# A change to a kernel

A Trainium2 kernel in raw Bass. Each change is traced through the code before it is run; then its result is given, and at the end why.

## The inputs

The reference program's inputs, by name, type and shape:

~~~text
x: float32 [32, 56, 256]
ctx_2048: float32 [32, 1500, 256]
mask_BxS2_bf1: bool [32, 1500]
mask_Bx1xSxS2_ff0: float32 [32, 1, 56, 1500]
L0_xattn_ln1_w: float32 [256]
L0_xattn_ln1_b: float32 [256]
L0_xattn_q_w: float32 [256, 256]
L0_xattn_q_b: float32 [256]
L0_xattn_k_w: float32 [256, 256]
L0_xattn_k_b: float32 [256]
L0_xattn_v_w: float32 [256, 256]
L0_xattn_v_b: float32 [256]
L0_xattn_cproj_w: float32 [256, 256]
L0_xattn_cproj_b: float32 [256]
L0_xattn_ln2_w: float32 [256]
L0_xattn_ln2_b: float32 [256]
L0_xattn_fc_w: float32 [256, 1024]
L0_xattn_fc_b: float32 [1024]
L0_xattn_proj_w: float32 [1024, 256]
L0_xattn_proj_b: float32 [256]
L1_xattn_Wq: float32 [256, 256]
L1_xattn_bq: float32 [256]
L1_xattn_Wk: float32 [256, 64]
L1_xattn_bk: float32 [64]
L1_xattn_Wv: float32 [256, 64]
L1_xattn_bv: float32 [64]
L1_xattn_Wo: float32 [256, 256]
L1_xattn_bo: float32 [256]
L1_xattn_gamma: float32 [256]
L1_xattn_beta: float32 [256]
~~~

## The kernel

This version passes the check below. Parts that the changes do not touch are left out, as marked.

~~~python
from contextlib import ExitStack
import numpy as np
import concourse.bass as bass
from concourse import mybir
F32 = mybir.dt.float32
BF16 = mybir.dt.bfloat16
U8 = mybir.dt.uint8
ALU = mybir.AluOpType
ACT = mybir.ActivationFunctionType
AX = mybir.AxisListType
B, LQ, D, LK = 32, 56, 256, 1500
TOK = B * LQ
KT = D // 128
KP = 128
NKT = -(-LK // KP)
LKP = NKT * KP
NCH, CH = 3, 500
HU = 8
COLS = HU * LQ
SLOTS = NKT
INNER = 4 * D
# ... lines 22 to 28 stand in the diff
CHUNK = 4 * SUB
NCHUNK = TOK // CHUNK
class Layer:
    def __init__(self, n, heads, kv_heads, eps):
        self.n, self.heads, self.kv, self.eps = n, heads, kv_heads, eps
        self.hd = D // heads
        self.ub = heads // HU
        self.upi = 2 * self.ub
        self.nu = B * self.ub
        self.hk = HU * kv_heads // heads
        self.m_row = 97 if n == 0 else 104
        self.kvd = kv_heads * self.hd
        self.second = 64 if n == 0 else LQ
        self.krows = min(128, self.kvd)
        self.scale = float(self.hd) ** -0.5
        if n == 0:
# ... lines 45 to 50 stand in the diff
L1 = Layer(1, 32, 8, 1e-6)
def wait(eng, sem, n, apart=False):
    if not isinstance(n, int):
        eng.wait_ge(sem, n)
        if apart:
            eng.nop(nofuse=True)
    elif n > 0:
# ... lines 58 to 68 stand in the diff
        def sb(name, shape, dt):
            return ctx.enter_context(nc.sbuf_tensor(P + name, shape, dt))
        def pb(name, shape, dt=F32):
            return ctx.enter_context(nc.psum_tensor(P + name, shape, dt))
        def sem(name):
            return ctx.enter_context(nc.semaphore(P + name))
        stack_k = [sb(f"stack_k{i}", [128, HK, LKP], BF16) for i in range(4)]
        stack_q = [sb(f"stack_q{i}", [128, HU, LQ], BF16) for i in range(4)]
        ctxt = [sb(f"ctxt{i}", [128, KT, LK], F32) for i in range(2)]
        k32 = [sb(f"k32_{i}", [128, 4 * KP if first else LK], F32) for i in range(2)]
        k_rest = sb("k_rest", [128, 4 * KP if first else LK], F32)
# ... lines 80 to 86 stand in the diff
        identb = sb("identb", [128, 128], BF16)
        pair_max = [sb(f"pair_max{i}", [128, 4, NCH], F32) for i in range(2)]
        row_max = sb("row_max", [128, 4], F32)
        max_rest = sb("max_rest", [128, 4], F32)
        neg_parts = [sb(f"neg_parts{i}", [128, 4, 3], BF16) for i in range(2)]
        neg_rows = [sb(f"neg_rows{i}", [3, HU, LQ], BF16) for i in range(2)]
        if not first:
            v_t = [sb(f"v_t{i}", [128, LKP], F32) for i in range(2)]
        if first:
            kmask_sb = [sb(f"kmask{i}", [128, LK], U8) for i in range(2)]
            bias_row = [sb(f"bias_row{i}", [1, LK], BF16) for i in range(2)]
        else:
            mask_f = sb("mask_f", [128, LK], F32)
            mask_rest = sb("mask_rest", [128, LK], F32)
            mask_p = [sb(f"mask_p{i}", [128, LK], BF16) for i in range(2)]
            mask_p2 = [sb(f"mask_p2_{i}", [128, LK], BF16) for i in range(2)]
            mask_01 = [sb(f"mask_01_{i}", [128, LK], F32) for i in range(2)]
            stack_m = [sb(f"stack_m{i}", [128, LKP], BF16) for i in range(2)]
# ... lines 105 to 107 left out
        pv = [pb(f"pv{i}", [128, 512]) for i in range(2)]
# ... lines 109 to 116 left out
        s_ot = [sem(f"o_t_stored{i}") for i in range(2)]
        s_scored = sem("exp_tile_scored")
        s_exp = sem("exp_done")
        s_pv = sem("probs_used")
        s_otc = sem("o_t_copied")
# ... lines 122 to 133 left out
        else:
            s_mf = sem("mask_loaded")
            s_ms = sem("mask_steps")
            s_m01 = sem("mask_01_done")
            s_m2 = sem("mask_p2_done")
            s_stm = sem("stack_m_loaded")
        def is_in(i, v, total=NU, per=UPI):
            return not isinstance(i, int) or 0 <= per * i + v < total
# ... lines 142 to 180 left out
        loads = [(w_sb[:, :, 0, :], wk.rearrange("(k p) n -> p k n", p=128)),
# ... lines 182 to 184 left out
        for s in range(4):
            loads.append((stack_k[s][128 - k_const.shape[0]:, :, 0:LK],
                          k_const.unsqueeze(1).to_broadcast([k_const.shape[0], HK, LK])))
            loads.append((stack_q[s][CR:, :, :], q_const.rearrange("p (h q) -> p h q", h=HU)))
        if not first:
            loads.append((i2[:], i2_d[:]))
        MEMSETS = 11 if first else 18
        KSTEPS = 4 * NCH
        def ready(eng):
            eng.wait_ge(s_const, 16 * len(loads))
# ... lines 195 to 197 left out
        def _(sp):
            for dst, src in loads:
                sp.dma_start(dst, src).then_inc(s_const, 16)
            ready(sp)
            def load_ctx(n, x):
                sp.dma_start(ctxt[x][:], ctx_t[n].rearrange("(k p) s -> p k s", p=128)).then_inc(s_ctx[x], 16)
                if first:
                    sp.dma_start(kmask_sb[x][:], kmask[n].rearrange("(o s) -> o s", o=1).to_broadcast([128, LK])
                                 ).then_inc(s_ctx[x], 16)
            load_ctx(0, 0)
# ... lines 208 to 225 stand in the diff
                        sp.dma_start(stack_q[w % 4][M:M + 3, :, :], neg_rows[w % 2][:]).then_inc(s_neg[w % 2], 16)
                    if is_in(i, v + 3):
                        w = v + 3
                        s = w % 4
                        wb = w // UB
                        wait(sp, s_scored, SLOTS * (UPI * i + w - 3), apart=True)
                        if first:
                            wait(sp, s_kstore[w % 2], 16 * (q(i, w, 2) + 1), apart=True)
                            wait(sp, s_bias, 2 * i + wb + 1, apart=True)
                            sp.dma_start(stack_k[s][96:97, :, 0:LK],
                                         bias_row[wb % 2][:].unsqueeze(1).to_broadcast([1, HK, LK])
                                         ).then_inc(s_stack[s], 16)
                            src_k = key_dram[w % 4]
                        else:
                            wait(sp, s_kstore[wb % 2], 16 * (i + wb // 2 + 1), apart=True)
                            wait(sp, s_m2, 2 * i + wb + 1, apart=True)
                            sp.dma_start(stack_k[s][CR:CR + LQ, :, 0:LK],
                                         mask_p2[wb % 2][0:LQ, :].unsqueeze(1).to_broadcast([LQ, HK, LK])
                                         ).then_inc(s_stack[s], 16)
                            src_k = key_dram[wb % 2, (w % UB) * HK * HD:(w % UB + 1) * HK * HD]
                        src_k = src_k.rearrange("(d h) p n -> d p h n", d=HD)
                        col = (2 * i + wb) * LQ
                        for r in range(6):
                            sp.dma_start(stack_k[s][r * HD:(r + 1) * HD, :, 0:LK],
                                         src_k[:, K_PART[r]]).then_inc(s_stack[s], 16)
                        sp.dma_start(stack_q[s][0:CR, :, :],
# ... lines 252 to 257 stand in the diff
                            wait(sp, s_vd, NKT * (n - 1), apart=True)
                        else:
                            wait(sp, s_kd, NCH * (n - 1), apart=True)
                            wait(sp, s_vt, NCH * (n - 1), apart=True)
                        load_ctx(n, (b + 1) % 2)
                    if first and is_in(i, v + 4):
                        w = v + 4
                        wait(sp, s_kp, KSTEPS * (UPI * i + w + 1), apart=True)
# ... lines 266 to 268 left out
            for p in range(2):
                sp.wait_ge(s_ot[p], 16 * (NU // 2))
        @block.gpsimd
        def _(pool):
            for x in range(2):
                nc.gpsimd.memset(v_sb[x][:], 1.0).then_inc(s_init, 1)
            for x in range(4):
                nc.gpsimd.memset(stack_k[x][:, :, LK:LKP], 0.0).then_inc(s_init, 1)
            if not first:
                for t in (mask_f, mask_01[0], mask_01[1]):
                    nc.gpsimd.memset(t[:], 0.0).then_inc(s_init, 1)
                for x in range(2):
                    nc.gpsimd.memset(stack_m[x][:], 0.0).then_inc(s_init, 1)
                    nc.gpsimd.memset(v_t[x][:, LK:LKP], 0.0).then_inc(s_init, 1)
            ready(pool)
            def split_keys(i, w, x, n, slot, free):
                rows = ly.krows
# ... lines 286 to 298 left out
            def body(i):
                for v in range(UPI):
# ... lines 301 to 304 left out
                    if first:
                        if v % UB == 0:
                            wait(pool, s_ctx[b % 2], 32 * (i + b // 2 + 2), apart=True)
                            wait(pool, s_stack[(v + 1) % 4], stack_count(i, v + 1), apart=True)
                            nc.gpsimd.tensor_scalar(bias_row[b % 2][:], kmask_sb[b % 2][0:1, :], -1.0, BIG,
                                                    ALU.add, ALU.mult).then_inc(s_bias, 1)
                    elif v % UB == 0:
                        wait(pool, s_mf, 32 * (n + 1), apart=True)
                        wait(pool, s_stm, 32 * n, apart=True)
                        wait(pool, s_ms, 4 * n, apart=True)
                        nc.gpsimd.tensor_scalar(mask_f[:], mask_f[:], -BIG, None, ALU.max).then_inc(s_ms, 1)
                        wait(pool, s_ms, 4 * n + 1, apart=True)
                        nc.gpsimd.tensor_copy(mask_p[0][:], mask_f[:]).then_inc(s_ms, 1)
                        wait(pool, s_ms, 4 * n + 2, apart=True)
                        nc.gpsimd.tensor_tensor(mask_rest[:], mask_f[:], mask_p[0][:], ALU.subtract).then_inc(s_ms, 1)
                        wait(pool, s_ms, 4 * n + 3, apart=True)
                        nc.gpsimd.tensor_copy(mask_p[1][:], mask_rest[:]).then_inc(s_ms, 1)
                    elif v % UB == 1:
                        wait(pool, s_ms, 4 * n + 4, apart=True)
                        wait(pool, s_stack[(v + 2) % 4], stack_count(i, v + 2), apart=True)
                        nc.gpsimd.tensor_tensor(mask_p2[b % 2][:], mask_rest[:], mask_p[1][:],
                                                ALU.subtract).then_inc(s_m2, 1)
                    elif v % UB == 2:
# ... lines 328 to 330 left out
                    else:
                        wait(pool, s_m2, n + 1, apart=True)
                        wait(pool, s_mxd, SLOTS * UB * (n - 1), apart=True)
                        nc.gpsimd.tensor_tensor(mask_01[b % 2][:], mask_f[:], mask_p2[b % 2][:],
                                                ALU.subtract).then_inc(s_m01, 1)
            iterations(pool, body)
        @block.scalar
        def _(act):
            def drain_o(i, v):
                p = v % 2
# ... lines 341 to 350 stand in the diff
                if kind == "V":
                    nc.scalar.copy(v_sb[(b + 1) % 2][0:keys_in(n), n, :, 0:HD],
                                   pj[0:keys_in(n), 0:ly.kvd].rearrange("p (h d) -> p h d", d=HD)).then_inc(s_vd, 1)
                elif kind == "T":
                    nc.scalar.copy(v_sb[(b + 1) % 2][0:KP, 4 * n:4 * n + 4, :, 0:HD],
                                   pj[0:KP, 0:4 * ly.kvd].rearrange("p (t h d) -> p t h d", h=ly.kv, d=HD)).then_inc(s_vd, 1)
                else:
                    nc.scalar.copy(v_t[b % 2][64:128, chunk(n)], pj[64:128, 0:chunk_len(n)]).then_inc(s_vt, 1)
            def body(i):
                k = 0
                for v in range(UPI):
                    for slot in range(SLOTS):
                        if is_in(i, v):
                            t = SLOTS * (UPI * i + v) + slot
                            act.wait_ge(s_scored, t + 1)
                            wait(act, s_pv, t + 1 - NPR)
                            n = SLOTS * v + slot
                            nc.scalar.activation(probs[n % NPR][0:KP, :], ex[n % 2][0:KP, 0:COLS],
                                                 ACT.Exp).then_inc(s_exp, 1)
                        if slot == 2 and is_in(i, v) and is_in(i, v - 1):
# ... lines 371 to 376 left out
            drain_o(NI - 1, UPI - 1)
        @block.vector
        def _(dve):
            for x in range(2):
                nc.vector.memset(pv[x][:], 0.0).then_inc(s_init, 1)
# ... lines 382 to 384 left out
            nc.vector.tensor_copy(identb[:], ident[:]).then_inc(s_identb, 1)
            def bank_event(i, v, kind, n, k):
                b = v // UB
                wait(dve, s_pjf, pj_base(i) + k + 1)
                if kind == "K":
                    if first:
# ... lines 391 to 395 left out
                        nc.vector.scalar_tensor_tensor(
                            out=key, in0=pj[:, 0:chunk_len(n)], scalar=bk_sb[:, w % UB:w % UB + 1],
                            in1=kmask_sb[b % 2][:, chunk(n)], op0=ALU.add, op1=ALU.mult).then_inc(s_kd, 1)
                        wait(dve, s_kd, NCH * (UPI * i + w) + n + 1)
# ... lines 400 to 412 left out
                else:
                    wait(dve, s_neg[(v + 1) % 2], 16 * q(i, v + 1, 2))
                    nc.vector.tensor_copy(
                        neg_rows[(v + 1) % 2][:].rearrange("p (a h) q -> p a h q", h=2),
                        pj[0:3, :].rearrange("p (a c) -> p a c", a=4)[:, :, 0:2 * ly.second].rearrange(
                            "p a (h q) -> p a h q", h=2)[:, :, :, 0:LQ]).then_inc(s_ng, 1)
            def body(i):
                k = 0
                for v in range(UPI):
                    for slot in range(SLOTS):
                        if is_in(i, v + 2):
# ... lines 424 to 426 left out
                            bank = mx[(SLOTS * w + slot) % NMX]
                            dst = pair_max[w % 2][:, pair, c:c + 1]
                            wait(dve, s_mxs, t + 1, apart=not first)
                            if first:
                                nc.vector.tensor_reduce(dst, bank[:, 0:CH], AX.X, ALU.max).then_inc(s_mxd, 1)
                            else:
                                wb = w // UB
                                if slot == 0 and w % UB == 0:
                                    wait(dve, s_m01, 2 * i + wb + 1, apart=True)
# ... lines 436 to 443 left out
                    if is_in(i, v + 2):
# ... lines 445 to 447 left out
                        wait(dve, s_mxd, SLOTS * (UPI * i + w + 1))
                        nc.vector.tensor_reduce(row_max[:], pair_max[w % 2][:], AX.X, ALU.max).then_inc(s_rm, 1)
                        wait(dve, s_rm, g + 1)
                        wait(dve, s_ng, UPI * i + w - 1)
                        nc.vector.tensor_scalar(parts[:, :, 0], row_max[:], -1.0, None, ALU.mult).then_inc(s_rm, 1)
                        wait(dve, s_rm, g + 2)
                        nc.vector.scalar_tensor_tensor(out=max_rest[:], in0=row_max[:], scalar=-1.0, in1=parts[:, :, 0],
                                                       op0=ALU.mult, op1=ALU.subtract).then_inc(s_rm, 1)
# ... lines 456 to 462 left out
        def _(pe):
            ready(pe)
            pe.wait_ge(s_identb, 1)
            def exp_scores(i, v, slot):
                s, b = v % 4, v // UB
                k = SLOTS * v + slot
                bank = ex[k % 2]
                keys = slice(slot * KP, (slot + 1) * KP)
                if slot == 0:
                    wait(pe, s_neg[v % 2], 16 * (q(i, v, 2) + 1))
                    if not first and v % UB == 0:
                        wait(pe, s_stm, 32 * (2 * i + b + 1))
                wait(pe, s_exp, SLOTS * (UPI * i + v) + slot - 1)
                if first:
                    for h in range(HU):
                        mm = nc.tensor.matmul(bank[0:KP, h * LQ:(h + 1) * LQ], stack_k[s][:, h, keys],
                                              stack_q[s][:, h, :], start=True, stop=True, skip_group_check=True)
                else:
                    nc.tensor.matmul(bank[0:KP, 0:COLS], stack_m[b % 2][:, keys], i2[:], start=True, stop=False,
                                     skip_group_check=True)
                    for g in range(HK):
                        n = HU // HK
                        mm = nc.tensor.matmul(bank[0:KP, g * n * LQ:(g + 1) * n * LQ], stack_k[s][:, g, keys],
                                              stack_q[s][:, g * n:(g + 1) * n, :], start=False, stop=True,
                                              skip_group_check=True)
                mm.then_inc(s_scored, 1)
            def max_scores(i, w, slot):
# ... lines 490 to 493 left out
                wait(pe, s_mxd, SLOTS * (UPI * i + w) + slot + 1 - NMX)
                bank = mx[(SLOTS * w + slot) % NMX]
                keys = slice(c * CH, (c + 1) * CH)
                if first:
                    for h in range(2):
                        head = 2 * pair + h
                        mm = nc.tensor.matmul(bank[64 * h:64 * h + LQ, 0:CH], stack_q[s][:, head, :],
                                              stack_k[s][:, head, keys], start=True, stop=True,
                                              skip_group_check=True)
                else:
                    mm = nc.tensor.matmul(bank[0:2 * LQ, 0:CH], stack_q[s][:, 2 * pair:2 * pair + 2, :],
                                          stack_k[s][:, pair // 2, keys], start=True, stop=True)
                mm.then_inc(s_mxs, 1)
            def use_probs(i, v, slot):
                b = v // UB
                k = SLOTS * v + slot
                p = probs[k % NPR]
                bank = pv[v % 2]
                pe.wait_ge(s_exp, SLOTS * (UPI * i + v) + slot + 1)
                if slot == 0:
                    wait(pe, s_otc, UPI * i + v - 1)
# ... lines 515 to 529 stand in the diff
                    v, kind, n = all_events(i)[k - 1]
                elif isinstance(i, int) and i < 0:
                    return
                else:
                    v, kind, n = all_events(i - 1 if isinstance(i, int) else i)[-1]
                    v -= UPI
                b = v // UB
                if kind in "VT":
                    wait(pe, s_vd, ly.v_copies * (2 * i + b + 1) + n + 1)
                elif kind == "K":
                    if not first:
                        wait(pe, s_vt, NCH * (2 * i + b + 2) + n + 1)
                    wait(pe, s_kd, NCH * (UPI * i + v + 4 if first else 2 * i + b + 2) + n + 1)
                else:
                    wait(pe, s_ng, UPI * i + v + 2)
            def bank_event(i, v, kind, n, k):
                b = v // UB
                proj_free(i, k)
                if kind == "V":
                    for kt in range(KT):
                        mm = nc.tensor.matmul(pj[0:keys_in(n), 0:ly.kvd],
                                              ctxt[(b + 1) % 2][:, kt, n * KP:n * KP + keys_in(n)],
                                              w_sb[:, kt, 1, :], start=(kt == 0), stop=(kt == KT - 1))
                    mm.then_inc(s_pjf, 1)
                elif kind == "K":
                    if n == 0 and (not first or v % UB == 0):
                        pe.wait_ge(s_ctx[b % 2], (32 if first else 16) * (i + b // 2 + 2))
                    m = (v % UB) * 128 if first else 0
                    for kt in range(KT):
                        mm = nc.tensor.matmul(pj[:, 0:chunk_len(n)],
                                              w_sb[:, kt].rearrange("p a n -> p (a n)")[:, m:m + 128],
                                              ctxt[b % 2][:, kt, chunk(n)],
                                              start=(kt == 0), stop=(kt == KT - 1))
                    mm.then_inc(s_pjf, 1)
                elif kind == "T":
                    wait(pe, s_vt, NCH * (2 * i + b + 1) + n + 1, apart=True)
                    for t in range(4):
                        at = (4 * n + t) * KP
                        mm = nc.tensor.transpose(pj[0:KP, t * ly.kvd:(t + 1) * ly.kvd],
                                                 v_t[(b + 1) % 2][64:128, at:at + KP], ident[64:128, 64:128])
                    mm.then_inc(s_pjf, 1)
                else:
                    wait(pe, s_np, UPI * i + v + 2)
                    for pair in range(4):
                        mm = nc.tensor.matmul(pj[0:3, pair * 128:(pair + 1) * 128], neg_parts[(v + 1) % 2][:, pair, :],
                                              identb[:], start=True, stop=True, skip_group_check=True)
                    mm.then_inc(s_pjf, 1)
            def body(i):
                k = 0
                for v in range(UPI):
                    for slot in range(SLOTS):
                        if is_in(i, v):
# ... lines 582 to 596 stand in the diff
    def begin(self, i):
        self.i, self.n = i, 0
    def link(self, ins, apart=False):
        ins.then_inc(self.sem, 1)
        self.n += 1
        wait(self.eng, self.sem, self.i * self.per + self.n, apart)
    def end(self):
        assert self.n == self.per, self.n
def row(v, n):
    return v.rearrange("(o n) -> o n", o=1).to_broadcast([128, n])
def row_stats(nc, link, x, eps, stats, aggr, inv_var):
    for s in range(4):
        link(nc.vector.bn_stats(stats[0:SUB, s, :], x[0:SUB, s, :]), apart=True)
        link(nc.vector.bn_aggr(aggr[0:SUB, s, :], stats[0:SUB, s, :]))
    link(nc.vector.tensor_scalar(inv_var[0:SUB, :], aggr[0:SUB, :, 1], eps, None, ALU.add))
    link(nc.vector.reciprocal(inv_var[0:SUB, :], inv_var[0:SUB, :]))
def normalize(nc, link, out, x, aggr, rstd):
    for s in range(4):
        link(nc.vector.tensor_scalar(out[0:SUB, s, :], x[0:SUB, s, :], aggr[0:SUB, s, 0:1], rstd[0:SUB, s:s + 1],
                                     ALU.subtract, ALU.mult))
def transpose_rows(nc, banks, x, ident):
    for kt in range(KT):
        for s in range(4):
            mm = nc.tensor.transpose(banks[kt][:, s * SUB:(s + 1) * SUB], x[0:SUB, s, kt * 128:(kt + 1) * 128],
                                     ident[0:SUB, 0:SUB])
    return mm
def project_queries(nc, banks, w, x_t):
    for m in range(2):
        for kt in range(KT):
            mm = nc.tensor.matmul(banks[m][:, 0:CHUNK], w[:, kt, m * 128:(m + 1) * 128], x_t[:, kt, :],
# ... lines 627 to 635 left out
def store_queries(sp, ly, q_stack, parts, i, s_out):
    rows = HU * ly.hd
    tiles = q_stack.rearrange("(m e) c h t -> e m c h t", e=128 // rows)
    for r in range(6):
        for e in range(128 // rows):
            dst = tiles[e, :, r * ly.hd:(r + 1) * ly.hd, :, bass.ds(i * CHUNK, CHUNK)]
            sp.dma_start(dst.rearrange("m d h t -> (d h) m t"),
                         parts[e * rows:(e + 1) * rows, Q_PART[r], :, :]).then_inc(s_out, 16)
def first_queries(nc, x, ln_w, ln_b, wq, bq, ident_d, q_stack):
    with ExitStack() as ctx:
        def sb(name, shape, dt=F32):
            return ctx.enter_context(nc.sbuf_tensor("q_" + name, shape, dt))
        def sem(name):
            return ctx.enter_context(nc.semaphore("q_" + name))
# ... lines 650 to 654 left out
        w, lw, lb, b, ident = (sb("w", [128, KT, D]), sb("lw", [128, 2]), sb("lb", [128, 2]), sb("b", [128, 2]),
                               sb("ident", [128, 128]))
# ... lines 657 to 661 left out
        s_xn, s_tp, s_xt, s_qp, s_q, s_dve = (sem("x_normed"), sem("x_transposed"), sem("x_t_done"),
                                              sem("queries_projected"), sem("queries_split"), sem("dve_steps"))
        loads = [(w[:], wq.rearrange("(k p) n -> p k n", p=128)), (lw[:], ln_w[:]), (lb[:], ln_b[:]),
# ... lines 665 to 667 left out
        def _(sp):
            for dst, src in loads:
                sp.dma_start(dst, src).then_inc(s_w, 16)
            with sp.Fori(0, NCHUNK) as i:
                sp.dma_start(x_sb[0:SUB], x[bass.ds(i * CHUNK, CHUNK), :].rearrange("(s p) d -> p s d", p=SUB)).then_inc(s_x, 16)
# ... lines 673 to 681 left out
        def _(dve):
            chain = Chain(dve, s_dve, 22)
            dve.wait_ge(s_w, 16 * len(loads))
            with dve.Fori(0, NCHUNK) as i:
# ... lines 686 to 692 left out
                dve.wait_ge(s_tp, i + 1)
# ... lines 694 to 703 left out
        def _(pe):
            pe.wait_ge(s_w, 16 * len(loads))
            with pe.Fori(0, NCHUNK) as i:
                pe.wait_ge(s_xn, i + 1)
                transpose_rows(nc, t_banks, xn, ident).then_inc(s_tp, 1)
                pe.wait_ge(s_xt, i + 1)
                project_queries(nc, q_banks, w, x_t).then_inc(s_qp, 1)
def middle(nc, x, o_t, bv, wc, bc, ln_w, ln_b, wf, bf, wp, bp, wq1, bq1, ident_d, hidden_d, q_stack):
    H, HD = L0.heads, L0.hd
    G = H // 4
    MF = INNER // 128
    with ExitStack() as ctx:
        def sb(name, shape, dt=F32):
            return ctx.enter_context(nc.sbuf_tensor("m_" + name, shape, dt))
        def sem(name):
            return ctx.enter_context(nc.semaphore("m_" + name))
        x_sb = sb("x", [128, 4, D])
        ot_sb = sb("ot", [128, G, CHUNK])
        inv = sb("inv", [128, 4, H])
        bv_sb = sb("bv", [128, KT])
        o_sb = sb("o", [128, 4, D])
# ... lines 725 to 733 left out
        lw, lb, bf_sb, bq_sb, ident = (sb("lw", [128, 2]), sb("lb", [128, 2]), sb("bf", [128, MF]), sb("bq", [128, 2]),
                                       sb("ident", [128, 128]))
        q32, rest = sb("q32", [128, 2, CHUNK]), sb("rest", [128, 2, CHUNK])
        parts = sb("parts", [128, 3, 2, CHUNK], BF16)
        bank = [ctx.enter_context(nc.psum_tensor(f"m_b{i}", [128, 512], F32)) for i in range(8)]
        s_w, s_in, s_out = sem("weights_loaded"), sem("inputs_loaded"), sem("outputs_stored")
        s_pe = sem("pe_stages")
        s_on, s_ot, s_yn, s_yt, s_x1, s_x1t, s_q, s_dve = (
# ... lines 742 to 744 left out
        loads = [(wc_sb[:], wc.rearrange("(k p) n -> p k n", p=128)), (wf_sb[:], wf.rearrange("(k p) n -> p k n", p=128)),
# ... lines 746 to 750 left out
        def _(sp):
            for dst, src in loads:
                sp.dma_start(dst, src).then_inc(s_w, 16)
            with sp.Fori(0, NCHUNK) as i:
                sp.dma_start(ot_sb[:], o_t[:, :, bass.ds(i * CHUNK, CHUNK)]).then_inc(s_in, 16)
                sp.dma_start(x_sb[0:SUB], x[bass.ds(i * CHUNK, CHUNK), :].rearrange("(s p) d -> p s d", p=SUB)).then_inc(s_in, 16)
# ... lines 757 to 763 left out
        def _(act):
            act.wait_ge(s_w, 16 * len(loads))
# ... lines 766 to 773 left out
        def _(dve):
            chain = Chain(dve, s_dve, 50)
            dve.wait_ge(s_w, 16 * len(loads))
            with dve.Fori(0, NCHUNK) as i:
# ... lines 778 to 786 left out
                dve.sem_inc(s_on, 1)
# ... lines 788 to 793 left out
                dve.sem_inc(s_ot, 1)
# ... lines 795 to 825 left out
        def _(pe):
            pe.wait_ge(s_w, 16 * len(loads))
            with pe.Fori(0, NCHUNK) as i:
                pe.wait_ge(s_in, 32 * i + 32)
                for s in range(4):
                    for g in range(G):
                        mm = nc.tensor.transpose(bank[s][0:SUB, g * 128:(g + 1) * 128],
                                                 ot_sb[:, g, s * SUB:(s + 1) * SUB], ident[:])
                mm.then_inc(s_pe, 1)
                pe.wait_ge(s_on, i + 1)
                transpose_rows(nc, bank[4:6], o_sb, ident).then_inc(s_pe, 1)
                pe.wait_ge(s_ot, i + 1)
                for s in range(4):
                    for kt in range(KT):
                        mm = nc.tensor.matmul(bank[6 + s // 2][0:SUB, (s % 2) * D:(s % 2 + 1) * D],
                                              t_sb[:, kt, s * SUB:(s + 1) * SUB], wc_sb[:, kt, :],
                                              start=(kt == 0), stop=(kt == KT - 1))
                mm.then_inc(s_pe, 1)
                pe.wait_ge(s_yn, i + 1)
                transpose_rows(nc, bank[4:6], yn, ident).then_inc(s_pe, 1)
                pe.wait_ge(s_yt, i + 1)
                for m in range(MF):
                    if m >= 4:
                        pe.wait_ge(s_gelu, i * MF + m - 3)
                    for kt in range(KT):
                        mm = nc.tensor.matmul(bank[m % 4][:, 0:CHUNK], wf_sb[:, kt, m * 128:(m + 1) * 128],
                                              t_sb[:, kt, :], start=(kt == 0), stop=(kt == KT - 1))
                    mm.then_inc(s_fc, 1)
                pe.wait_ge(s_gelu, i * MF + MF)
                for s in range(4):
                    for m in range(MF):
                        mm = nc.tensor.matmul(bank[6 + s // 2][0:SUB, (s % 2) * D:(s % 2 + 1) * D],
                                              act_t[:, m, s * SUB:(s + 1) * SUB], wp_sb[:, m, :],
                                              start=(m == 0), stop=(m == MF - 1))
                mm.then_inc(s_pe, 1)
                pe.wait_ge(s_x1, i + 1)
# ... lines 862 to 870 stand in the diff
        def sem(name):
            return ctx.enter_context(nc.semaphore("l_" + name))
        x_sb = sb("x", [128, 4, D])
        ot_sb = sb("ot", [128, G, CHUNK])
        inv = sb("inv", [128, 4, H])
        bv_sb = sb("bv", [128, KT])
        o_sb = sb("o", [128, 4, D])
        t_sb = sb("t", [128, KT, CHUNK])
        hid, yn = sb("hid", [128, 4, D]), sb("yn", [128, 4, D])
        stats, aggr = sb("stats", [128, 4, 6]), sb("aggr", [128, 4, 2])
        inv_var, rstd = sb("inv_var", [128, 4]), sb("rstd", [128, 4])
        s_var, s_rstd = sem("variances_done"), sem("rstd_done")
        wo_sb, bo_sb, ga_sb, be_sb, ident = (sb("wo", [128, KT, D]), sb("bo", [128, D]), sb("ga", [128, D]),
                                             sb("be", [128, D]), sb("ident", [128, 128]))
        bank = [ctx.enter_context(nc.psum_tensor(f"l_b{i}", [128, 512], F32)) for i in range(8)]
        s_w, s_in, s_out = sem("weights_loaded"), sem("inputs_loaded"), sem("outputs_stored")
# ... lines 887 to 893 stand in the diff
        def _(sp):
            for dst, src in loads:
                sp.dma_start(dst, src).then_inc(s_w, 16)
            with sp.Fori(0, NCHUNK) as i:
                sp.dma_start(ot_sb[:], o_t[:, :, bass.ds(i * CHUNK, CHUNK)]).then_inc(s_in, 16)
                sp.dma_start(x_sb[0:SUB], hidden_d[bass.ds(i * CHUNK, CHUNK), :].rearrange("(s p) d -> p s d", p=SUB)).then_inc(s_in, 16)
                wait(sp, s_y, i + 1, apart=True)
                sp.dma_start(out_d[bass.ds(i * CHUNK, CHUNK), :].rearrange("(s p) d -> p s d", p=SUB),
                             yn[0:SUB]).then_inc(s_out, 16)
            sp.wait_ge(s_out, 16 * NCHUNK)
        @block.scalar
        def _(act):
            with act.Fori(0, NCHUNK) as i:
                act.wait_ge(s_var, i + 1)
# ... lines 908 to 928 stand in the diff
                    chain.link(nc.vector.tensor_scalar(t_sb[:, kt, :], bank[4 + kt][:, 0:CHUNK], bv_sb[:, kt:kt + 1],
                                                       None, ALU.add))
                dve.sem_inc(s_ot, 1)
                for s in range(4):
                    chain.link(nc.vector.tensor_tensor(x_sb[0:SUB, s, :], x_sb[0:SUB, s, :], bo_sb[0:SUB, :], ALU.add))
                dve.wait_ge(s_pe, 2 * i + 2)
                for s in range(4):
                    src = bank[6 + s // 2][0:SUB, (s % 2) * D:(s % 2 + 1) * D]
                    chain.link(nc.vector.tensor_tensor(hid[0:SUB, s, :], src, x_sb[0:SUB, s, :], ALU.add))
                row_stats(nc, chain.link, hid, L1.eps, stats, aggr, inv_var)
                dve.sem_inc(s_var, 1)
                dve.wait_ge(s_rstd, i + 1)
                normalize(nc, chain.link, yn, hid, aggr, rstd)
                for s in range(4):
                    chain.link(nc.vector.tensor_tensor(yn[0:SUB, s, :], yn[0:SUB, s, :], ga_sb[0:SUB, :], ALU.mult))
                for s in range(4):
                    chain.link(nc.vector.tensor_tensor(yn[0:SUB, s, :], yn[0:SUB, s, :], be_sb[0:SUB, :], ALU.add))
                dve.sem_inc(s_y, 1)
                dve.wait_ge(s_out, 16 * i + 16)
                chain.end()
        @block.tensor
        def _(pe):
            pe.wait_ge(s_w, 16 * len(loads))
# ... lines 952 to 962 stand in the diff
                pe.wait_ge(s_ot, i + 1)
                for s in range(4):
                    for kt in range(KT):
                        mm = nc.tensor.matmul(bank[6 + s // 2][0:SUB, (s % 2) * D:(s % 2 + 1) * D],
                                              t_sb[:, kt, s * SUB:(s + 1) * SUB], wo_sb[:, kt, :],
                                              start=(kt == 0), stop=(kt == KT - 1))
                mm.then_inc(s_pe, 1)
def build(nc, a, out):
    def scratch(name, shape, dt=F32):
        return nc.dram_tensor(name, shape, dt, kind="Internal").ap()
# ... lines 973 to 979 stand in the diff
    attention(nc, L0, q0, a["ctx_t"], a["kmask"], None, a[w0 + "k_w"], a[w0 + "k_b"], a[w0 + "v_w"],
              a["k_const0"], a["q_const0"], a["i2"], a["ident"], keys0, o_t0)
    middle(nc, a["x"], o_t0, a[w0 + "v_b"], a[w0 + "cproj_w"], a[w0 + "cproj_b"], a[w0 + "ln2_w"], a[w0 + "ln2_b"], a[w0 + "fc_w"],
# ... lines 983 to 989 stand in the diff
    v = v.reshape(v.shape[:-1] + (units, heads, hd))
    return np.ascontiguousarray(np.swapaxes(v, -1, -2).reshape(v.shape[:-3] + (-1,)))
def layouts(inputs, bf16):
    a = {n: np.ascontiguousarray(v) for n, v in inputs.items() if n.startswith("L")}
    for ly, q_names, k_names in ((L0, ("L0_xattn_q_w", "L0_xattn_q_b"), ("L0_xattn_k_w", "L0_xattn_k_b")),
                                 (L1, ("L1_xattn_Wq", "L1_xattn_bq"), ("L1_xattn_Wk", "L1_xattn_bk"))):
        for n in q_names:
            a[n] = by_unit(a[n], ly.ub, HU, ly.hd)
        for n in k_names:
            a[n] = by_unit(a[n], ly.ub, ly.hk, ly.hd)
    for n in COLUMNS:
        v = a[n].reshape(-1)
        a[n] = np.ascontiguousarray(v.reshape(-1, min(128, v.size)).T)
    bv = np.ascontiguousarray(inputs["L1_xattn_bv"]).reshape(L1.kv, 1, L1.hd)
    a["bv_heads1"] = np.ascontiguousarray(
        np.broadcast_to(bv, (L1.kv, L1.heads // L1.kv, L1.hd)).reshape(KT, 128).T)
    a["x"] = np.ascontiguousarray(inputs["x"]).reshape(TOK, D)
    a["ctx_t"] = np.ascontiguousarray(np.asarray(inputs["ctx_2048"]).transpose(0, 2, 1))
# ... lines 1008 to 1013 stand in the diff
    k1 = np.zeros((24, LK))
    k1[0:3] = 1
    q0 = np.zeros((32, COLS))
    q0[0] = 1
    q1 = np.zeros((80, COLS))
    q1[0:LQ] = eye
    i2 = np.zeros((128, COLS))
    i2[0:LQ] = eye
    i2[LQ:2 * LQ] = eye
# ... lines 1023 to 1025 left out
def kernel(**inputs):
# ... lines 1027 to 1029 left out
    arrays = layouts(inputs, mybir.dt.np(BF16))
# ... lines 1031 to 1036 left out
~~~

## The check

Each version is built for the chip and then run in the instruction-level simulator with its race detector on. The run must end, and the outputs must be finite and agree with the reference within bounds. A version can fail by a data race, a semaphore race, a deadlock, NaN or inf, wrong values, a read of memory that it has not written, or a refusal by the build. The simulator fills memory that was never written with NaN and refuses most reads of bytes that still belong to an earlier tile. The race detector takes semaphore waits and drains, with what follows from them, as order. Queue order serves between TensorE's matmuls and transposes, except in the row-tile case below; on another engine it does not order a compute instruction's write after an earlier compute instruction's read, whatever the distance. It also counts as data races, when nothing orders them, two engines on one PSUM bank and 32-partition quadrant, reads included; two matmuls from different row tiles of one tiling mode into one bank and quadrant; and two Pool instructions in which different Q7 cores both read or both write the same 16 partitions, the cores being counted from each operand's start partition. A wait on an engine's compute instruction covers its earlier compute instructions. Most reads of SBUF or PSUM bytes last written under another tensor's name are refused, padding included.

## Change 1, to the kernel above

~~~diff
--- before.py
+++ after.py
@@ -22,7 +22,6 @@
 BIG = float(2.0 ** 126)
 K_PART = (0, 0, 0, 1, 1, 2)
 Q_PART = (0, 1, 2, 0, 1, 0)
-NPR = 3
 NMX = 3
 STACK_DMAS = 9
 SUB = 2 * LQ
@@ -45,6 +44,7 @@
             self.events = {0: "V", 1: "V", 2: "V", 3: "m", 4: "V", 5: "V", 6: "K", 7: "V", 8: "K", 10: "K"}
         else:
             self.events = {3: "m", 5: "T", 8: "K"}
+        self.npr = 3 if n == 0 else 4
         self.vt = NKT // self.ub
         self.v_copies = NKT if n == 0 else NCH
 L0 = Layer(0, 16, 16, 1e-5)
@@ -58,11 +58,12 @@
         eng.wait_ge(sem, n)
 def attention(nc, ly, q_stack, ctx_t, kmask, amask, wk, bk, wv, k_const, q_const, i2_d, ident_d, key_dram, o_t):
     P = f"a{ly.n}_"
-    UB, UPI, NU, HD, HK = ly.ub, ly.upi, ly.nu, ly.hd, ly.hk
+    UB, UPI, NU, HD, HK, NPR = ly.ub, ly.upi, ly.nu, ly.hd, ly.hk, ly.npr
     NI = B // 2
     M = ly.m_row
     CR = 6 * HD
     VW = HD + 1
+    OG = 2 if ly.n == 0 else 4
     VROW = ly.kv * VW
     first = ly.n == 0
     with ExitStack() as ctx:
@@ -80,7 +81,7 @@
         k_parts = [sb(f"k_parts{i}", [128, 3, LK], BF16) for i in range(2)]
         v_sb = [sb(f"v_sb{i}", [128, NKT, ly.kv, VW], F32) for i in range(2)]
         probs = [sb(f"probs{i}", [128, COLS], F32) for i in range(NPR)]
-        ot_sb = [sb(f"ot_sb{i}", [128, 2, LQ], F32) for i in range(2)]
+        ot_sb = [sb(f"ot_sb{i}", [128, OG, LQ], F32) for i in range(2)]
         w_sb = sb("w_sb", [128, KT, 2, ly.kvd], F32)
         bk_sb = sb("bk_sb", [128, 2], F32)
         ident = sb("ident", [128, 128], F32)
@@ -208,18 +209,6 @@
             def body(i):
                 for v in range(UPI):
                     b = v // UB
-                    if not first and v % UB == 0 and is_in(i, b + 2, B, 2):
-                        n = 2 * i + b + 2
-                        wait(sp, s_m01, n, apart=True)
-                        for h in range(2):
-                            sp.dma_start(mask_f[h * LQ:(h + 1) * LQ, :], amask[n]).then_inc(s_mf, 16)
-                    if not first and v % UB == 0 and is_in(i, b + 1, B, 2):
-                        n = 2 * i + b + 1
-                        wait(sp, s_m2, n + 1, apart=True)
-                        wait(sp, s_scored, SLOTS * UB * (n - 1), apart=True)
-                        for h in range(2):
-                            sp.dma_start(stack_m[(b + 1) % 2][h * LQ:(h + 1) * LQ, 0:LK],
-                                         mask_p[h][h * LQ:(h + 1) * LQ, :]).then_inc(s_stm, 16)
                     if is_in(i, v + 1):
                         w = v + 1
                         wait(sp, s_ng, UPI * i + w + 1, apart=True)
@@ -252,6 +241,18 @@
                                      q_stack[w % UB, :, :, bass.ds(col, LQ)]).then_inc(s_stack[s], 16)
                         sp.dma_start(stack_q[s][M:M + 3, :, :],
                                      q_const[q_const.shape[0] - 3:, :].rearrange("p (h q) -> p h q", h=HU)).then_inc(s_stack[s], 16)
+                    if not first and v % UB == 0 and is_in(i, b + 2, B, 2):
+                        n = 2 * i + b + 2
+                        wait(sp, s_m01, n, apart=True)
+                        for h in range(2):
+                            sp.dma_start(mask_f[h * LQ:(h + 1) * LQ, :], amask[n]).then_inc(s_mf, 16)
+                    if not first and v % UB == 0 and is_in(i, b + 1, B, 2):
+                        n = 2 * i + b + 1
+                        wait(sp, s_m2, n + 1, apart=True)
+                        wait(sp, s_scored, SLOTS * UB * (n - 1), apart=True)
+                        for h in range(2):
+                            sp.dma_start(stack_m[(b + 1) % 2][h * LQ:(h + 1) * LQ, 0:LK],
+                                         mask_p[h][h * LQ:(h + 1) * LQ, :]).then_inc(s_stm, 16)
                     if v % UB == UB - 1 and is_in(i, b + 3, B, 2):
                         n = 2 * i + b + 3
                         if first:
@@ -341,10 +342,10 @@
                 b = v // UB
                 wait(act, s_pv, SLOTS * (UPI * i + v + 1))
                 wait(act, s_ot[p], 16 * q(i, v, 2))
-                nc.scalar.copy(ot_sb[p][:], pv[p][:, 0:2 * LQ].rearrange("p (g q) -> p g q", g=2)).then_inc(s_otc, 1)
+                nc.scalar.copy(ot_sb[p][:], pv[p][:, 0:OG * LQ].rearrange("p (g q) -> p g q", g=OG)).then_inc(s_otc, 1)
                 wait(act, s_otc, UPI * i + v + 1)
-                g = 2 * (v % UB)
-                act.dma_start(o_t[:, g:g + 2, bass.ds((2 * i + b) * LQ, LQ)], ot_sb[p][:]).then_inc(s_ot[p], 16)
+                g = OG * (v % UB)
+                act.dma_start(o_t[:, g:g + OG, bass.ds((2 * i + b) * LQ, LQ)], ot_sb[p][:]).then_inc(s_ot[p], 16)
             def bank_event(i, v, kind, n, k):
                 b = v // UB
                 wait(act, s_pjf, pj_base(i) + k + 1)
@@ -515,15 +516,22 @@
                     if v % UB == 0:
                         wait(pe, s_vd, ly.v_copies * (2 * i + b + 1))
                 rows = keys_in(slot)
-                n = 1 if first else 2
-                for g in range(HU // 4 // n):
-                    for j in range(4):
-                        head = (v % UB) * HU + 4 * g + j if first else 2 * (v % UB) + j // 2
-                        at = (4 * g + j) * n * LQ
-                        mm = nc.tensor.matmul(bank[32 * j:32 * j + VW, g * n * LQ:(g + 1) * n * LQ],
-                                              v_sb[b % 2][0:rows, slot, head, :], p[0:rows, at:at + n * LQ],
-                                              start=(slot == 0 and g == 0), stop=(slot == SLOTS - 1),
-                                              skip_group_check=True)
+                if first:
+                    for g in range(2):
+                        for j in range(4):
+                            head = 4 * g + j
+                            mm = nc.tensor.matmul(bank[32 * j:32 * j + VW, g * LQ:(g + 1) * LQ],
+                                                  v_sb[b % 2][0:rows, slot, (v % UB) * HU + head, :],
+                                                  p[0:rows, head * LQ:(head + 1) * LQ],
+                                                  start=(slot == 0 and g == 0), stop=(slot == SLOTS - 1),
+                                                  skip_group_check=True)
+                else:
+                    for g in range(2):
+                        j = 2 * (slot % 2) + g
+                        mm = nc.tensor.matmul(bank[32 * j:32 * j + VW, 0:4 * LQ],
+                                              v_sb[b % 2][0:rows, slot, 2 * (v % UB) + g, :],
+                                              p[0:rows, g * 4 * LQ:(g + 1) * 4 * LQ],
+                                              start=(slot < 2), stop=(slot >= SLOTS - 2), skip_group_check=True)
                 mm.then_inc(s_pv, 1)
             def proj_free(i, k):
                 if k > 0:
@@ -582,15 +590,17 @@
                             exp_scores(i, v, slot)
                         if is_in(i, v + 2):
                             max_scores(i, v + 2, slot)
-                        if slot > 0 and is_in(i, v):
-                            use_probs(i, v, slot - 1)
-                        if slot == 0 and is_in(i, v - 1):
-                            use_probs(i, v - 1, SLOTS - 1)
+                        for back in ((1,) if first else (2, 1) if slot % 2 == 0 else ()):
+                            if slot > 0 and is_in(i, v):
+                                use_probs(i, v, slot - back)
+                            if slot == 0 and is_in(i, v - 1):
+                                use_probs(i, v - 1, SLOTS - back)
                         for kind, n in pj_events(i, v, slot):
                             bank_event(i, v, kind, n, k)
                             k += 1
             iterations(pe, body)
-            use_probs(NI - 1, UPI - 1, SLOTS - 1)
+            for back in ((1,) if first else (2, 1)):
+                use_probs(NI - 1, UPI - 1, SLOTS - back)
 class Chain:
     def __init__(self, eng, sem, per):
         self.eng, self.sem, self.per, self.n, self.i = eng, sem, per, 0, 0
@@ -862,9 +872,10 @@
                 transpose_rows(nc, bank[4:6], out, ident).then_inc(s_pe, 1)
                 pe.wait_ge(s_x1t, i + 1)
                 project_queries(nc, bank[0:2], wq_sb, t_sb).then_inc(s_qp, 1)
-def last(nc, hidden_d, o_t, bv, wo, bo, gamma, beta, ident_d, out_d):
+def last(nc, hidden_d, o_t, bv, wo, bo, gamma, beta, ident_d, fold_d, out_d):
     H, HD = L1.heads, L1.hd
-    G = H // 4
+    G = H // 2
+    VW = HD + 1
     with ExitStack() as ctx:
         def sb(name, shape, dt=F32):
             return ctx.enter_context(nc.sbuf_tensor("l_" + name, shape, dt))
@@ -887,7 +898,9 @@
         s_tp, s_pe, s_on, s_ot, s_y, s_dve = (
             sem("sums_transposed"), sem("pe_stages"), sem("o_normed"), sem("o_t_done"),
             sem("output_done"), sem("dve_steps"))
-        loads = [(bv_sb[:], bv[:]), (wo_sb[:], wo.rearrange("(k p) n -> p k n", p=128)), (bo_sb[:], row(bo, D)), (ga_sb[:], row(gamma, D)),
+        fold = sb("fold", [128, 2 * VW])
+        loads = [(bv_sb[:], bv[:]), (wo_sb[:], wo.rearrange("(k p) n -> p k n", p=128)), (bo_sb[:], row(bo, D)),
+                 (ga_sb[:], row(gamma, D)), (fold[:], fold_d[:]),
                  (be_sb[:], row(beta, D)), (ident[:], ident_d[:])]
         block = ctx.enter_context(nc.Block())
         @block.sync
@@ -908,21 +921,17 @@
                 nc.scalar.activation(rstd[0:SUB, :], inv_var[0:SUB, :], ACT.Sqrt).then_inc(s_rstd, 1)
         @block.vector
         def _(dve):
-            chain = Chain(dve, s_dve, 56)
+            chain = Chain(dve, s_dve, 40)
             dve.wait_ge(s_w, 16 * len(loads))
             with dve.Fori(0, NCHUNK) as i:
                 chain.begin(i)
                 dve.wait_ge(s_in, 32 * i + 32)
                 for s in range(4):
-                    dve.wait_ge(s_tp, 4 * i + s + 1)
-                    for half in range(2):
-                        o = bank[(2 * s) % 4 + half][0:SUB, :].rearrange("p (u r j c) -> p u r j c", u=2, r=2, j=4)
-                        iv = inv[0:SUB, s, 16 * half:16 * half + 16].rearrange("p (u j r) -> p u r j", u=2, r=2)
-                        chain.link(nc.vector.reciprocal(iv, o[:, :, :, :, HD]))
-                        ov = o_sb[0:SUB, s, 128 * half:128 * half + 128].rearrange("p (u j r d) -> p u r j d", u=2, r=2, j=4)
-                        for u in range(2):
-                            chain.link(nc.vector.tensor_tensor(ov[:, u], o[:, u, :, :, 0:HD],
-                                                               iv[:, u].unsqueeze(3).to_broadcast([SUB, 2, 4, HD]), ALU.mult))
+                    o = bank[s][0:SUB, 0:H * VW].rearrange("p (h c) -> p h c", c=VW)
+                    chain.link(nc.vector.reciprocal(inv[0:SUB, s, :], o[:, :, HD]))
+                    chain.link(nc.vector.tensor_tensor(
+                        o_sb[0:SUB, s, :].rearrange("p (h d) -> p h d", d=HD), o[:, :, 0:HD],
+                        inv[0:SUB, s, :].unsqueeze(2).to_broadcast([SUB, H, HD]), ALU.mult))
                     dve.sem_inc(s_on, 1)
                 dve.wait_ge(s_pe, 2 * i + 1)
                 for kt in range(KT):
@@ -952,11 +961,11 @@
             with pe.Fori(0, NCHUNK) as i:
                 pe.wait_ge(s_in, 32 * i + 32)
                 for s in range(4):
-                    if s >= 2:
-                        pe.wait_ge(s_on, 4 * i + s - 1)
+                    o = bank[s][0:SUB, 0:H * VW].rearrange("p (u g c r) -> p u c g r", g=2, c=4, r=VW)
                     for g in range(G):
-                        mm = nc.tensor.transpose(bank[(2 * s) % 4 + g // 4][0:SUB, (g % 4) * 128:(g % 4 + 1) * 128],
-                                                 ot_sb[:, g, s * SUB:(s + 1) * SUB], ident[:])
+                        mm = nc.tensor.matmul(o[:, g // 4, g % 4], ot_sb[:, g, s * SUB:(s + 1) * SUB],
+                                              fold[:].rearrange("p (g r) -> p g r", r=VW), start=True, stop=True,
+                                              skip_group_check=True)
                     mm.then_inc(s_tp, 1)
                 pe.wait_ge(s_on, 4 * i + 4)
                 transpose_rows(nc, bank[4:6], o_sb, ident).then_inc(s_pe, 1)
@@ -973,7 +982,7 @@
     q0, q1 = (scratch(f"q_stack{ly.n}", [ly.ub, 6 * ly.hd, HU, TOK], BF16) for ly in (L0, L1))
     keys0 = scratch("key_parts0", [4, 128, 3, LK], BF16)
     keys1 = scratch("key_parts1", [2, L1.kvd, 3, LK], BF16)
-    o_t0, o_t1 = scratch("o_t0", [128, L0.heads // 4, TOK]), scratch("o_t1", [128, L1.heads // 4, TOK])
+    o_t0, o_t1 = scratch("o_t0", [128, L0.heads // 4, TOK]), scratch("o_t1", [128, L1.heads // 2, TOK])
     hidden = scratch("hidden", [TOK, D])
     w0, w1 = "L0_xattn_", "L1_xattn_"
     first_queries(nc, a["x"], a[w0 + "ln1_w"], a[w0 + "ln1_b"], a[w0 + "q_w"], a[w0 + "q_b"], a["ident"], q0)
@@ -983,7 +992,7 @@
            a[w0 + "fc_b"], a[w0 + "proj_w"], a[w0 + "proj_b"], a[w1 + "Wq"], a[w1 + "bq"], a["ident"], hidden, q1)
     attention(nc, L1, q1, a["ctx_t"], None, a["amask"], a[w1 + "Wk"], a[w1 + "bk"], a[w1 + "Wv"],
               a["k_const1"], a["q_const1"], a["i2"], a["ident"], keys1, o_t1)
-    last(nc, hidden, o_t1, a["bv_heads1"], a[w1 + "Wo"], a[w1 + "bo"], a[w1 + "gamma"], a[w1 + "beta"], a["ident"], out)
+    last(nc, hidden, o_t1, a["bv_heads1"], a[w1 + "Wo"], a[w1 + "bo"], a[w1 + "gamma"], a[w1 + "beta"], a["ident"], a["fold"], out)
 COLUMNS = ["L0_xattn_" + n for n in ("ln1_w", "ln1_b", "q_b", "k_b", "v_b", "ln2_w", "ln2_b", "fc_b")] + [
     "L1_xattn_bq", "L1_xattn_bk"]
 def by_unit(v, units, heads, hd):
@@ -1008,6 +1017,11 @@
     a["kmask"] = np.ascontiguousarray(inputs["mask_BxS2_bf1"]).view(np.uint8)
     a["amask"] = np.ascontiguousarray(inputs["mask_Bx1xSxS2_ff0"]).reshape(B, LQ, LK)
     a["ident"] = np.eye(128, dtype=np.float32)
+    width = L1.hd + 1
+    fold = np.zeros((4, 32, 2, width), np.float32)
+    for j in range(4):
+        fold[j, 0:width, j % 2] = np.eye(width)
+    a["fold"] = fold.reshape(128, 2 * width)
     eye = np.tile(np.eye(LQ), (1, HU))
     k0 = np.zeros((32, LK))
     k0[1:4] = 1
~~~

### Trace

**Step 1. Hunks in order.**
- `NPR` moves into the layer: `self.npr`, 3 for L0 and 4 for L1. It touches `probs` and the `s_pv` distance.
- `OG` is 2 or 4. It sizes `ot_sb` and the drain of `pv`.
- SP: the `mask_f` and `stack_m` loads move below the `neg_rows` and `stack` loads.
- `drain_o` copies `OG*LQ` columns and stores `OG` groups.
- `use_probs`, L1: two matmuls per slot, with quadrants chosen by slot parity.
- PE body: L1 calls `use_probs` in pairs at even slots, and the tail does the same.
- `last`: `fold_d`, `G = 16`, `VW = 9`, a `fold` load, chain 40, a new DVE normalisation, and a PE fold matmul in place of the transposes.
- `build` and `layouts`: `o_t1` gets 16 groups, and `a["fold"]` is built.

**Step 2. `probs` ring and paired PV.** L1 has 12 slots and UPI = 8, so 96 slots per trip, and 96 % 4 = 0. L0 has 48, and 48 % 3 = 0. Can PE and ACT block each other? Take even global slot t. PE issues score t after `s_exp` >= t-1, then PV t-2 and PV t-1; the latter waits `s_exp` >= t. Exp t-1 waits `s_pv` >= t-4, while the pair at t-2 has already brought it to t-2. Odd slot t+1 needs `s_exp` >= t, which is met. At t+2, exp t+1 needs `s_pv` >= t-2, and it is t. At t = 0 of a later unit, PV 10 and 11 of v-1 are issued. In trip 0 with v = 0, `is_in(0, -1)` is false. With a loop register, v-1 = -1 gives k = -2, -1, so buffers 2, 3, `pv[1]` and `v_sb[1]`, which agree with unit 7. The tail issues slots 10 and 11. Each slot is consumed once.

**Step 3. The drain.** ACT's drain of v-1 at slot 2 waits `s_pv` >= 12v, reached at PE slot 0 of v. PV slot 0 of v waits `s_otc` >= v-1, supplied by the drain of v-2 during unit v-1. The order is not cyclic.

**Step 4. PV accumulation.** Slot 0 gives j = 0, 1 with `start`; slot 1 gives j = 2, 3 with `start` (`slot < 2`). Slot 2 accumulates into 0 and 1, and slots 10 and 11 stop. Could one start clear another's bits? The Trainium skill's PSUM page limits the clear to the bank and the quadrants written; each j has its own quadrant, so no. Output is 9 by 224 columns in one bank. Rows 9..31 of a quadrant hold the zeros of `nc.vector.memset(pv[x][:], 0.0)`, so the drain over 128 rows is finite. Last slot: 1500 - 1408 = 92 rows, still the full row tile.

**Step 5. V buffer reuse.** T events come at slot 5, after the last PV of the previous batch at slot 0. ACT's copy waits `s_pjf` from a later PE instruction, which covers those reads.

**Step 6. SP move.** In unit 4b, SP now passes `s_ng` and the stack load of 4b+3 before loading mask b+2. Does anything before that point need the mask? The stack load waits `s_m2` >= `2 * i + wb + 1` for its own batch, filled earlier. The moved loads keep their waits: `s_m01` n for `mask_f`, and `s_m2` n+1 plus `s_scored` 48(n-1) for `stack_m`. `s_ng` for 4b+1 comes from PE slot 3 of unit 4b and needs only masks from earlier batches. The Pool index lines (301 to 304) are left out; from the printed waits no cycle appears.

**Step 7. Space.** L1 attention grows by 1792 + 896 bytes per partition. `last` has `ot_sb` of 16 * 448 * 4 = 28672 bytes, with other tensors a few KiB each. No space question arises.

**Step 8. Fold arithmetic.** `o_t1[32j+r, 4u+c]` holds component r of head 8u + 4(j%2) + c, for one slot parity. `fold[j, r, j%2, r] = 1` sums j and j+2. The output view splits 288 columns as (u g c r) = 4*2*4*9, and `o[:, g // 4, g % 4]` is [112, 2, 9], its free dims equal to those of the moving operand. Read back as `(h c)`, h = 8u+4g+c. Component 8 is the sum, because `v_sb` is memset to 1.0 there. The values are right if the reads come after the writes. `fold` is counted in `16 * len(loads)`.

**Step 9. Chain count.** Formerly 4*2*(1+2) = 24 links stood in this part; now there are 4*2 = 8. 56 - 24 + 8 = 40, equal to the constant.

**Step 10. Synchronisation around `bank[s]` in `last`.** PE writes four banks with `mm.then_inc(s_tp, 1)`. What does DVE wait on? The removed block contained `dve.wait_ge(s_tp, 4 * i + s + 1)`. The added block begins `o = bank[s][0:SUB, 0:H * VW]...` and goes straight to `nc.vector.reciprocal(inv[0:SUB, s, :], o[:, :, HD])`. The only wait before it in the trip is `dve.wait_ge(s_in, 32 * i + 32)`, preceded by the weights wait. `s_in` is the DMA count, and PE waits for the very same value before its first fold matmul. At i = 0, s = 0, both engines are released by `s_in` = 32: PE writes `bank[0]` with 16 matmuls, and DVE reads columns 8, 17, ..., 287 of `bank[0]`. Nothing orders them.

**Step 11. Could another wait supply it?** `s_pe` >= 2i+1 is waited after all four s. Chain waits are on DVE's own `s_dve`. The `s_on` increments run from DVE to PE, the other way. So for s = 0..3 every read of bank s is unordered with the PE write into the same bank and quadrants. The PSUM page warns that such an overlap raises `PSUM_COLLISION`. The read would also meet bytes not yet written under the `l_b0` name at i = 0, a second face of the same fault.

**Step 12. The reverse side.** PE's removed `s_on` wait for s >= 2 guarded reuse of banks 0 to 3; each s now has its own bank, and `pe.wait_ge(s_on, 4 * i + 4)` before `transpose_rows` orders the next trip's writes after these reads. That removal is sound.

**Step 13. Weighing.** The attention changes close. The DVE read of `bank[0]` in `last` has no wait on `s_tp`, on any schedule. The race is expected to be reported first; the unwritten or stale read from the same missing order is the nearest alternative, and wrong values come behind it. The forecast is a data race on the PSUM banks between PE and DVE.

Verdict before the run: it fails with a data race (chance of passing: 3 in 100).

### Result

The version read memory that it had not written, or went out of bounds.

~~~text
RuntimeError: Attempt to read data for psum tensor l_b0 (id: 29) accessed memory that's potentially conflicting with
  - a1_mx0 (line 73, 
~~~

## Trying a fix

Steps 10 and 11 found it: with no wait on `s_tp`, the DVE `reciprocal` reads `l_b0` (id 29) before the fold matmul. Its bytes still belong to `a1_mx0`, allocated at line 73; the message is cut there. The repair restores that wait for all four banks.

~~~diff
--- before.py
+++ after.py
@@ -928,4 +928,5 @@
                 dve.wait_ge(s_in, 32 * i + 32)
                 for s in range(4):
+                    dve.wait_ge(s_tp, 4 * i + s + 1)
                     o = bank[s][0:SUB, 0:H * VW].rearrange("p (h c) -> p h c", c=VW)
                     chain.link(nc.vector.reciprocal(inv[0:SUB, s, :], o[:, :, HD]))
~~~

PE raises `s_tp` once per bank, four per trip, so the count `4 * i + s + 1` covers all 16 matmuls into `bank[s]`. PE needs nothing from DVE before them except the previous trip's work, so no cycle forms. The chain stays at 40 and no space is added. The remaining risk is a race in the paired PV code or the moved SP loads that the early stop hid; their printed waits appear to close. Chance of passing: 88 in 100.

The patched version passed the check.

The run confirms that the missing wait on `s_tp` was the fault, and with it the whole version passes; the patched version was not run on a chip. The patch cures the fault. PE may still fill the next bank while DVE reads `bank[s]`, so no overlap that the data allow is given up, and every part of the change stays. The pass does not test the moved SP loads or the paired PV on their own.

## Why change 1 failed

The deciding rule is in the stated check: most reads of SBUF or PSUM bytes last written under another tensor's name are refused. Before the change `dve.wait_ge(s_tp, 4 * i + s + 1)` protected these reads, because PE attaches the increment to the last instruction for each s.

A chip would be harmed (not run): the Trainium skill's PSUM page says TensorE writing and VectorE reading one bank and quadrant together raises `PSUM_COLLISION`, with wrong read data, and a read ahead of the write returns old contents.

The trace in hindsight. Steps 10 and 11 found the cause, and Step 11 even named the read of bytes "not yet written under the `l_b0` name". Step 13 then forecast that the race would be reported first. That forecast was false, and Step 11 had already said what the first DVE read meets in trip 0. DVE's first instruction after the common release is already the `reciprocal` on `bank[0]`, while PE must first run matmuls to fill that bank, the last at columns up to 287. The rule on another tensor's bytes was in the stated check.

Step 8 is right about the operands' shapes and the head order, and the patched version passes with both as they are.

To carry over. When a rewritten loop drops a cross-engine wait before the first read of a freshly allocated tensor, in PSUM or in SBUF, check what that first read meets in trip 0: under this check it can be refused as another tensor's bytes before any race is reported.
